# A change to a kernel

A Trainium2 kernel in raw Bass. Each change is traced through the code before it is run; then its result is given, and at the end why.

## The inputs

From the reference program:

~~~python
kernel_name = 'mk_xattn_ffn_d4_seqx_r8_c27f85'
~~~

The reference program's inputs, by name, type and shape:

~~~text
x: float32 [4, 512, 128]
ctx_768: float32 [4, 77, 96]
mask_BxS2_bf1: bool [4, 77]
L0_xattn_Wq: float32 [128, 1024]
L0_xattn_Wk: float32 [96, 1024]
L0_xattn_Wv: float32 [96, 1024]
L0_xattn_Wo: float32 [1024, 128]
L0_xattn_bo: float32 [128]
L0_ffn_gate_w: float32 [8, 128]
L0_ffn_w1: float32 [8, 128, 128]
L0_ffn_w2: float32 [8, 128, 128]
L0_ffn_w3: float32 [8, 128, 128]
L0_ffn_sw1: float32 [128, 128]
L0_ffn_sw2: float32 [128, 128]
L0_ffn_sw3: float32 [128, 128]
L0_ffn_expert_bias: float32 [8]
L1_xattn_Wq: float32 [128, 1024]
L1_xattn_Wk: float32 [96, 1024]
L1_xattn_Wv: float32 [96, 1024]
L1_xattn_Wo: float32 [1024, 128]
L1_xattn_bo: float32 [128]
L1_ffn_Wr: float32 [128, 8]
L1_ffn_norm_w: float32 [8, 128]
L1_ffn_Wg: float32 [8, 128, 256]
L1_ffn_Wu: float32 [8, 128, 256]
L1_ffn_Wd: float32 [8, 256, 128]
L1_ffn_f_norm: float32 [128]
L1_ffn_fWg: float32 [128, 64]
L1_ffn_fWu: float32 [128, 64]
L1_ffn_fWd: float32 [64, 128]
L2_xattn_g_norm: float32 [128]
L2_xattn_null_kv: float32 [2, 64]
L2_xattn_Wq: float32 [128, 1024]
L2_xattn_Wkv: float32 [96, 2048]
L2_xattn_Wout: float32 [1024, 128]
L2_xattn_g_out: float32 [128]
L2_ffn_gate_w: float32 [8, 128]
L2_ffn_lb_bias: float32 [8]
L2_ffn_expert_gate_w: float32 [8, 64, 128]
L2_ffn_expert_up_w: float32 [8, 64, 128]
L2_ffn_expert_down_w: float32 [8, 128, 64]
L2_ffn_shared_gate_w: float32 [128, 128]
L2_ffn_shared_up_w: float32 [128, 128]
L2_ffn_shared_down_w: float32 [128, 128]
L3_xattn_wq: float32 [128, 128]
L3_xattn_bq: float32 [128]
L3_xattn_wk: float32 [128, 96]
L3_xattn_bk: float32 [128]
L3_xattn_wv: float32 [128, 96]
L3_xattn_bv: float32 [128]
L3_xattn_wo: float32 [128, 128]
L3_xattn_bo: float32 [128]
L3_ffn_ln_gamma: float32 [128]
L3_ffn_ln_beta: float32 [128]
L3_ffn_router_w: float32 [8, 128]
L3_ffn_w12: float32 [8, 1024, 128]
L3_ffn_w3: float32 [8, 128, 512]
~~~

## The kernel

This version passes the check below. Parts that the changes do not touch are left out, as marked.

~~~python
from contextlib import ExitStack
import numpy as np
import concourse.bass as bass
from concourse import mybir
F32 = mybir.dt.float32
BF16 = mybir.dt.bfloat16
U8 = mybir.dt.uint8
I32 = mybir.dt.int32
ALU = mybir.AluOpType
ACT = mybir.ActivationFunctionType
AX = mybir.AxisListType
P = 128
B, S, D, CD, NK = 4, 512, 128, 96, 77
T = B * S // P
TPB = S // P
E = 8
# ... lines 17 to 23 left out
KEYS = [NK, NK, NK + 1, NK]
PER = [2, 1, 2, 16]
CHUNKS = [8, 8, 8, 1]
HALVES = [2, 1, 2, 2]
LAG = [2, 3, 2, 2]
GROUP = [2, 4, 2, 2]
PEEL = [2, 1, 2, 2]
SCALE = [64 ** -0.5, 128 ** -0.5, 64 ** -0.5, 8 ** -0.5]
KMAX = NK + 1
UNIT0 = [T * sum(HALVES[:l]) for l in range(4)]
PADV = 128
# ... lines 35 to 43 left out
C_ID, C_ONE, C_TRI, C_IOTA, C_BM, C_GO = 0, 128, 256, 384, 512, 528
# ... lines 45 to 64 left out
POW0 = [sum(POWS[:s]) for s in range(8)]
def fused_decoder_kernel(nc, x, ctxT, mask, consts, rows, aw, fw, ew, slots, made, out):
    with ExitStack() as ctx:
        def sb(name, shape, dt=F32):
            return ctx.enter_context(nc.sbuf_tensor(name, shape, dt))
        def sem(name):
            return ctx.enter_context(nc.semaphore(name))
# ... lines 72 to 76 left out
        KV = sb("KV", [P, 8, B * NK + 1])
        VB = sb("VB", [P, 8, 2 * PADV + 2 * KMAX])
# ... lines 79 to 89 left out
        CT = sb("CT", [CD, B * NK])
        CN = sb("CN", [P, C_END])
# ... lines 92 to 97 left out
        BMS = sb("BMS", [P, 16])
# ... lines 99 to 118 left out
        W9 = sb("W9", [P, T, EB])
        S9 = sb("S9", [P, T, EB])
        W2 = sb("W2", [P, 4, E])
        PS = ctx.enter_context(nc.psum_tensor("PS", [P, 8, 512], F32))
        ident = CN[:, C_ID:C_ID + P]
        ones = CN[:, C_ONE:C_ONE + P]
        before = CN[:, C_TRI:C_TRI + P]
        iota = CN[:, C_IOTA:C_IOTA + T * E].rearrange("p (t e) -> p t e", e=E)
        headmask = CN[:, C_BM:C_BM + 16]
        g_out = CN[:, C_GO:C_GO + P]
        g_norm, null_k, null_v, bq, bk, bv = (CN[:, C_COL + i:C_COL + i + 1] for i in range(6))
        spare = CN[:, C_SPARE:C_SPARE + 2 * T].rearrange("p (k t) -> p k t", k=2)
        gamma, beta = (FC[:, F3[n]:F3[n] + 1] for n in ("gamma", "beta"))
        x_in, const_in, stored = sem("x_in"), sem("const_in"), sem("stored")
        aw_in = [sem(f"aw_in{l}") for l in range(4)]
        fw_in = [sem(f"fw_in{l}") for l in range(4)]
# ... lines 135 to 140 stand in the diff
        score_ready, max_ready, sub_ready, exp_ready = sem("score_ready"), sem("max_ready"), sem("sub_ready"), sem("exp_ready")
        sum_ready, inv_ready, prob_ready = sem("sum_ready"), sem("inv_ready"), sem("prob_ready")
        pt_ready, pte_ready, out_ready, upd_done = sem("pt_ready"), sem("pte_ready"), sem("out_ready"), sem("upd_done")
        o_chain, o_eps, o_rstd = sem("o_chain"), sem("o_eps"), sem("o_rstd")
        zero_made, slots_clear, r_idx, scattered = sem("zero_made"), sem("slots_clear"), sem("r_idx"), sem("scattered")
        ws_in, xs_in, y_out = ([sem(f"{n}{k}") for k in range(2)] for n in ("ws_in", "xs_in", "y_out"))
        xs_blank, ids_set, ids_ready, rows_copied = sem("xs_blank"), sem("ids_set"), sem("ids_ready"), sem("rows_copied")
        xs_turned, xts_ready, y_made, ys_ready = sem("xs_turned"), sem("xts_ready"), sem("y_made"), sem("ys_ready")
        y_back = [sem(f"y_back{b}") for b in range(B)]
        x_acc = sem("x_acc")
        f_xn, f_xt, f_xta, f_gate = sem("f_xn"), sem("f_xt"), sem("f_xta"), sem("f_gate")
        r_chain, r_logit, r_exp, r_count, r_sums, r_done, wn_done = (
            sem("r_chain"), sem("r_logit"), sem("r_exp"), sem("r_count"), sem("r_sums"), sem("r_done"), sem("wn_done"))
        e_up, e_act, e_mul, e_down, e_acc = sem("e_up"), sem("e_act"), sem("e_mul"), sem("e_down"), sem("e_acc")
        t_in, t_up, t_act, t_mul, t_tr, t_ev, t_out, t_upd = (sem(n) for n in (
            "t_in", "t_up", "t_act", "t_mul", "t_tr", "t_ev", "t_out", "t_upd"))
        xres_done, bms_made = sem("xres_done"), sem("bms_made")
        block = ctx.enter_context(nc.Block())
        VB3 = VB[:, :, :].rearrange("p j n -> p (j n)")
        def gview(l):
            return G[:, 0:B * HEADS[l] * KEYS[l]].rearrange("p (b h k) -> p b h k", b=B, k=KEYS[l])
        def prview(l, i):
            return PR[:, i, 0:8 * KEYS[l]].rearrange("p (h k) -> p h k", k=KEYS[l])
# ... lines 164 to 178 left out
        def in_groups(eng, l, body):
            n, peel = GROUP[l], PEEL[l]
# ... lines 181 to 194 left out
        def outputs_written(l, k, e):
            n = 16 * SLOT_TILES[l]
            done = n * ((e - k) // 2 + 1) if isinstance(e, int) else n // 2 * (e - k + 2)
            return ROUND[l] * 16 * SLOT_TILES[1] * E // 2 + done
        def turn_at(l):
            return max(1, STEPS[l] - 2)
        def steps_of(l):
            return [(g, n, sum(GROUPS[l][:g]), c) for g, n in enumerate(GROUPS[l]) for c in range(HID[l])]
        def at(start, n):
            return slice(start, start + n) if isinstance(start, int) else bass.ds(start, n)
        def before_by(l, ph, n):
            return (ph - n) % GROUP[l]
        def last(t):
            return isinstance(t, int) and t == T - 1
        def batch_of(t):
            return t // TPB
        def windows(l, r, m):
            wide = PER[l] * KEYS[l]
            return [(j, PADV + r - j * wide) for j in range(CHUNKS[l]) if r < (j + 1) * wide and j * wide < r + m]
        def rows_of(l, c):
            return min(P, 8 * KEYS[l] - P * c)
        def prep_counts(l):
# ... lines 217 to 222 stand in the diff
            sp.dma_start(CT[:, :], ctxT).then_inc(const_in, 16)
            sp.dma_start(CN[:, :], consts).then_inc(const_in, 16)
            sp.dma_start(BO[:, :], rows).then_inc(const_in, 16)
            sp.dma_start(MK[:, :], mask).then_inc(const_in, 16)
            sp.dma_start(AW[:, :], aw[0]).then_inc(aw_in[0], 16)
            sp.dma_start(X[:, :, :], x.rearrange("(t p) d -> p t d", p=P)).then_inc(x_in, 16)
            sp.dma_start(FA[:, 0:F0["end"]], fw[0]).then_inc(fw_in[0], 16)
            sp.dma_start(FB[:, :], fw[1]).then_inc(fw_in[1], 16)
            sp.dma_start(FC[:, :], fw[3]).then_inc(fw_in[3], 16)
            sp.wait_ge(zero_made, 1)
            for l in (1, 3):
                n = SLOT_TILES[l]
                sp.dma_start(slots[l].rearrange("(e p j) d -> p e (j d)", p=P, j=n),
                             XS[:, 0, 0:n, :].rearrange("p j d -> p (j d)").unsqueeze(1).to_broadcast([P, E, n * ROW])).then_inc(slots_clear, 16)
                sp.dma_start(made[l].rearrange("(p n) d -> p n d", p=P),
                             XS[:, 0, 0, 0:D].unsqueeze(1).to_broadcast([P, 2 * T, D])).then_inc(slots_clear, 16)
# ... lines 239 to 265 left out
            def outputs_back(l):
                for q in range(2):
                    sp.wait_ge(y_out[q], 16 * SLOT_TILES[1] * E // 2 + 16 * SLOT_TILES[3] * E // 2 * ROUND[l])
# ... lines 269 to 272 left out
            for l in (1, 2):
                sp.wait_ge(p_mm, PREP0[l])
                sp.dma_start(AW[:, :], aw[l]).then_inc(aw_in[l], 16)
            sp.wait_ge(t_upd, T)
# ... lines 277 to 279 left out
            sp.wait_ge(p_mm, PREP0[3])
# ... lines 281 to 289 left out
        def _(pe):
            mm = nc.tensor.matmul
            def prep(l, between):
                k, g, v, vw = prep_counts(l)
                n0 = PREP0[l]
                pe.wait_ge(aw_in[l], 16)
                if l == 0:
                    pe.wait_ge(const_in, 64)
                slot = [n0]
                def bank():
                    wait(pe, p_ev, slot[0] - 1)
                    slot[0] += 1
                    return 6 + (slot[0] - 1) % 2
                wide = 1024 if l < 3 else P
                for j in range(k):
                    bk_ = bank()
                    mm(PS[:, bk_, 0:B * NK], AW[0:CD, j * P:(j + 1) * P], CT[:, :], start=True, stop=True).then_inc(p_mm, 1)
                if l < 3:
                    dh = P // PER[l]
                    for h in range(g):
                        j, r = h // PER[l], dh * (h % PER[l])
                        if h == 0:
                            pe.wait_ge(p_ev, n0 + k)
                            if l == 2:
                                pe.wait_ge(null_in, 1)
                        bk_ = bank()
                        n = B * NK + (l == 2)
                        mm(PS[:, bk_, 0:n], AW[r:r + dh, 2048 + j * P:2048 + (j + 1) * P], KV[r:r + dh, j, 0:n],
                           start=True, stop=True).then_inc(p_mm, 1)
                between()
# ... lines 320 to 325 stand in the diff
                    for hf in range(HALVES[l]):
                        for part in ([0, 1, 2, 3], [4]):
                            bk_ = bank()
                            for c in part:
                                m = rows_of(l, c)
                                r = 8 * KEYS[l] * hf + P * c
                                ws = windows(l, r, m) if l < 3 else [(0, r)]
                                for n, (j, col) in enumerate(ws):
                                    lhs = VB[:, j, col:col + m] if l < 3 else VB3[:, col:col + m]
                                    op = mm(PS[0:m, bk_, (c % 4) * P:(c % 4 + 1) * P], lhs,
                                            AW[:, w0 + j * P:w0 + (j + 1) * P], start=(n == 0), stop=(n == len(ws) - 1))
                            op.then_inc(p_mm, 1)
            def attention(l):
                H, K8 = HALVES[l], 8 * KEYS[l]
                t0, u0 = T * l, UNIT0[l]
                lag = LAG[l]
                pe.wait_ge(p_ev, PREP0[l + 1])
                if l == 2:
                    pe.wait_ge(mask_made, 1)
                if l == 3:
                    pe.wait_ge(gk_done, B)
# ... lines 347 to 357 left out
                def scores(t, ph, hf):
# ... lines 359 to 368 left out
                    g = gview(l).rearrange("p b h k -> p b (h k)")[:, batch_of(t), (hf * K8):(hf * K8) + K8]
# ... lines 370 to 405 left out
                def body(t, ph):
                    nxt, old = (ph + 1) % 2, before_by(l, ph, lag)
# ... lines 408 to 432 left out
                for t in range(T - lag, T):
                    for hf in range(H):
                        transpose_p(t, t % GROUP[l], hf, lambda: pe.wait_ge(xtb_ready, t0 + T))
                        project(t, t % GROUP[l], hf)
# ... lines 437 to 448 left out
                    for j in range(TPB):
                        t = b * TPB + j
                        op = mm(PS[:, 4 + b % 2, j * P:(j + 1) * P], RW[:, 0, t, 0:D], ident, is_transpose=True, start=True, stop=True)
                    op.then_inc(f_xt, 1)
                    if b:
                        gates(b - 1)
                gates(B - 1)
            def router(l):
                if l in (1, 3):
                    m = RT[:, 5, :, :].rearrange("p t e -> p (t e)")
                    pe.wait_ge(r_count, l)
                    mm(PS[:, 0, 0:T * E], before, m, start=True, stop=True)
                    mm(PS[:, 1, 0:T * E], ones, m, start=True, stop=True).then_inc(r_sums, 1)
                if l == 2:
                    pe.wait_ge(r_count, 2)
# ... lines 464 to 470 stand in the diff
                    if g == 0:
                        pe.wait_ge(t_in, t + 1)
                    wait(pe, t_mul, n - 1)
                    q = (par * 3 + g) % 2
                    mm(PS[:, 2 * q, 0:384], XTB[:, par, :], FA[:, F0["up"] + g * 768:F0["up"] + g * 768 + 384], start=True, stop=True)
                    mm(PS[:, 2 * q + 1, 0:384], XTB[:, par, :], FA[:, F0["up"] + g * 768 + 384:F0["up"] + g * 768 + 768],
                       start=True, stop=True).then_inc(t_up, 1)
                def turn(t, par, g):
                    n = t * 3 + g
                    q = (par * 3 + g) % 2
                    pe.wait_ge(t_mul, n + 1)
                    wait(pe, t_ev, n)
                    for k in range(3):
                        op = mm(PS[:, 4, k * P:(k + 1) * P], HS[:, q, k * P:(k + 1) * P], ident, is_transpose=True, start=True, stop=True)
                    op.then_inc(t_tr, 1)
# ... lines 486 to 534 left out
                            pe.wait_ge(e_acc, q0 + b * Q + o - 1)
                        for j in range(TPB):
                            op = mm(PS[:, 4 + o % 2, j * P:(j + 1) * P], HS[lo:hi, n % 2, j * P:(j + 1) * P],
                                    fbuf[lo:hi, fo["down"] + c * P:fo["down"] + (c + 1) * P],
                                    start=(j == 0), stop=True, skip_group_check=True)
                        op.then_inc(e_down, 1)
                with pe.Fori(0, B) as b:
                    for n in range(N):
                        up(b, n)
                        if n:
                            down(b, n - 1)
                    down(b, N - 1)
                    pe.wait_ge(e_mul, n0 + (b + 1) * N)
                    pe.wait_ge(e_acc, q0 + (b + 1) * Q)
            def sparse_experts(l):
                G, N, H = len(GROUPS[l]), STEPS[l], HID[l]
# ... lines 551 to 556 stand in the diff
                    for g, n in enumerate(GROUPS[l]):
                        for j in range(n):
                            op = mm(PS[:, 6 + (g if G == 2 else k), j * P:(j + 1) * P], XS[:, k, sum(GROUPS[l][:g]) + j, 0:D], ident,
                                    is_transpose=True, start=True, stop=True)
                    op.then_inc(xs_turned, 1)
                def up(e, k, n):
                    g, tiles, before, c = steps[n]
                    q = (k * N + n) % 2
                    if n == 0:
                        pe.wait_ge(xts_ready, E * r + e + 1)
                        pe.wait_ge(ws_in[k], 16 * (E // 2 * r + (e - k) // 2 + 1) if isinstance(e, int) else 8 * (e - k) + 16 * (E // 2 * r + 1))
                    wait(pe, e_mul, n0 + e * N + n - 1)
                    rhs = XTS[:, k, before * P:(before + tiles) * P]
                    mm(PS[:, q, 0:tiles * P], WS[:, k, c * P:(c + 1) * P], rhs, start=True, stop=True)
                    mm(PS[:, 2 + q, 0:tiles * P], WS[:, k, (H + c) * P:(H + c + 1) * P], rhs, start=True, stop=True).then_inc(e_up, 1)
                def down(e, k, n):
# ... lines 573 to 579 left out
                                WS[:, k, (2 * H + c) * P:(2 * H + c + 1) * P],
                                start=(c == 0 and j == 0), stop=(c == H - 1), skip_group_check=True)
                    if c == H - 1:
                        op.then_inc(y_made, 1)
                def pair(e0):
                    more = not (isinstance(e0, int) and e0 == E - 2)
                    for k in range(2):
                        for n in range(N):
                            up(e0 + k, k, n)
                            if n == turn_at(l) and (k == 0 or more):
                                turn(e0 + k + 1, 1 - k)
                            if n:
                                down(e0 + k, k, n - 1)
                            elif k:
                                down(e0, 0, N - 1)
                    down(e0 + 1, 1, N - 1)
# ... lines 596 to 601 stand in the diff
                if l < 3:
                    prep(l + 1, lambda: router(l))
                else:
                    router(l)
                if l == 0:
                    experts0()
                if l in (1, 2):
# ... lines 609 to 614 stand in the diff
            def prep(l):
                k, g, v, vw = prep_counts(l)
                slot = [PREP0[l]]
                def bank():
                    slot[0] += 1
                    act.wait_ge(p_mm, slot[0])
                    return 6 + (slot[0] - 1) % 2
                bkv = [bk, bv] if l == 3 else [0.0, 0.0]
                def take(dst, src, bias):
                    if l == 3:
                        return A(dst, src, ACT.Identity, bias=bias)
                    return A(dst, src, ACT.Copy)
                if l > 0:
                    act.wait_ge(vb_ready, B * l)
                for j in range(k):
                    b_ = bank()
                    take(KV[:, j, 0:B * NK], PS[:, b_, 0:B * NK], bkv[0]).then_inc(p_ev, 1)
                for h in range(g):
                    b_ = bank()
                    o = 1 if l == 2 else 0
                    dst = gview(l)[:, :, h, o:o + NK]
                    src = PS[:, b_, 0:B * NK].rearrange("p (b k) -> p b k", k=NK)
                    if l == 2:
                        A(dst, src, ACT.Copy, scale=gcol[:, 0:1])
                        A(gview(l)[:, :, h, 0:1], PS[:, b_, B * NK:B * NK + 1].unsqueeze(1).to_broadcast([P, B, 1]),
                          ACT.Copy, scale=gcol[:, 0:1]).then_inc(p_ev, 1)
                    else:
                        A(dst, src, ACT.Copy, scale=float(SCALE[l])).then_inc(p_ev, 1)
# ... lines 643 to 648 stand in the diff
                        A(VW[:, b, hf * 5:hf * 5 + 4, :], PS[:, b_, :].rearrange("p (c d) -> p c d", d=D), ACT.Copy).then_inc(p_ev, 1)
                        b_ = bank()
                        m = rows_of(l, 4)
                        A(VW[0:m, b, hf * 5 + 4, :], PS[0:m, b_, 0:D], ACT.Copy).then_inc(p_ev, 1)
            def attention(l):
                H = HALVES[l]
                t0, u0 = T * l, UNIT0[l]
                def x_out(t, par):
                    act.wait_ge(xt_ready, t0 + t + 1)
                    if l < 3:
                        wait(act, score_ready, u0 + (t - 1) * H)
                    else:
                        wait(act, q_ready, t - 1)
                    A(XTB[:, par, :], PS[:, 5, P:2 * P], ACT.Copy).then_inc(xtb_ready, 1)
                def q_out(t, par):
                    act.wait_ge(q_ready, t + 1)
# ... lines 665 to 671 left out
                def expo(t, ph, hf):
                    u = t * H + hf
                    act.wait_ge(sub_ready, u0 + u + 1)
                    p = prview(l, ph * H + hf)
                    A(p, p, ACT.Exp).then_inc(exp_ready, 1)
                x_out(0, 0)
                if l == 3:
                    q_out(0, 0)
                lag = LAG[l]
                def body(t, ph):
                    nxt = (ph + 1) % 2
                    first = isinstance(t, int) and t == 0
                    for hf in range(H):
                        if not (isinstance(t, int) and t < lag):
                            p_out(t - lag, hf)
                        if hf == 0 and not last(t):
# ... lines 688 to 695 stand in the diff
            def front(l):
                if l == 3:
                    act.wait_ge(fw_in[3], 16)
                for b in range(B):
                    act.wait_ge(f_xt, B * l + b + 1)
                    dst = XTA[:, b * S:(b + 1) * S]
                    if l == 3:
                        A(dst, PS[:, 4 + b % 2, :], ACT.Identity, bias=beta, scale=gamma).then_inc(f_xta, 1)
                    else:
                        A(dst, PS[:, 4 + b % 2, :], ACT.Copy).then_inc(f_xta, 1)
            def router(l):
                if l == 0:
                    act.wait_ge(f_gate, B)
                    A(RT[:, 0, :, :], PS[:, 3, 0:T * E].rearrange("p (t e) -> p t e", e=E), ACT.Exp, scale=-1.0).then_inc(r_exp, 1)
                else:
# ... lines 711 to 748 left out
            def sparse_experts(l):
# ... lines 750 to 752 left out
                def turned(e, k):
                    act.wait_ge(xs_turned, E * r + e + 1)
                    wait(act, e_up, n0 + (e - 1) * N)
                    for g, tiles in enumerate(GROUPS[l]):
                        before = sum(GROUPS[l][:g])
# ... lines 758 to 763 left out
                    op.then_inc(xts_ready, 1)
# ... lines 765 to 769 left out
                def output(e, k, n):
# ... lines 771 to 774 left out
                    wait(act, y_out[k], outputs_written(l, k, e - 2))
                    y0 = output_buffer(l, k, g)
                    A(YS[:, y0:y0 + tiles, :], PS[:, 4 + (k * G + g) % 2, 0:tiles * P].rearrange("p (j d) -> p j d", d=D), ACT.Copy).then_inc(ys_ready, 1)
                def pair(e0):
                    more = not (isinstance(e0, int) and e0 == E - 2)
                    for k in range(2):
                        for n in range(N):
                            gate(e0 + k, k, n)
                            if n == turn_at(l) and (k == 0 or more):
                                turned(e0 + k + 1, 1 - k)
                            if n:
                                output(e0 + k, k, n - 1)
                            elif k:
                                output(e0, 0, N - 1)
                    output(e0 + 1, 1, N - 1)
                turned(0, 0)
                in_expert_pairs(act, pair)
            act.wait_ge(const_in, 64)
# ... lines 793 to 798 stand in the diff
                router(l)
                if l < 3:
                    prep(l + 1)
                if l == 0:
                    experts0()
                if l in (1, 2):
# ... lines 805 to 810 stand in the diff
            def powers(l, stage):
                for n in range(POWS[stage]):
                    c = POW0[stage] + n
                    pool.wait_ge(var_ready, c + 1)
                    g.tensor_tensor(SM[:, 8 + n, :], SM[:, 6 + n, :], NH[:, :], ALU.pow).then_inc(pow_ready, 1)
            def prep(l):
                if l < 3:
                    wait(pool, p_ev, PREP0[l])
                    g.memset(VB[:, :, :], 0.0).then_inc(vb_zero, 1)
                    pool.wait_ge(vb_zero, l + 1)
                if l == 2:
                    pool.wait_ge(vb_ready, B * 2)
                    g.tensor_copy(KV[:, :, B * NK:B * NK + 1], null_k.unsqueeze(1).to_broadcast([P, 8, 1])).then_inc(null_in, 1)
                    pool.wait_ge(null_in, 1)
                    for hh in range(2):
                        r = 64 * hh
                        c = PADV + hh * KEYS[2]
                        g.tensor_copy(VB[r:r + 64, :, c:c + 1], CN[r:r + 64, C_COL + 2:C_COL + 3].unsqueeze(1).to_broadcast([64, 8, 1])).then_inc(null_in, 1)
                        pool.wait_ge(null_in, 2 + hh)
                if l == 1:
                    pool.wait_ge(fw_in[1], 16)
                    for o in (F1["g"], F1["u"]):
# ... lines 833 to 850 stand in the diff
                def normalise(t, ph, hf):
                    u = t * H + hf
                    q = (ph * H + hf) % 2
                    pool.wait_ge(inv_ready, u0 + u + 1)
                    p = prview(l, ph * H + hf)
                    g.tensor_tensor(p, p, RI[:, q, :].unsqueeze(2).to_broadcast([P, 8, KEYS[l]]), ALU.mult).then_inc(prob_ready, 1)
                def o_pow(t, par):
                    pool.wait_ge(o_eps, t + 1)
                    g.tensor_tensor(OR[:, par, :], OE[:, par, :], NH[:, 0:1], ALU.pow).then_inc(o_rstd, 1)
                def body(t, ph):
                    if l == 2 and not (isinstance(t, int) and t <= lag):
                        o_pow(t - lag - 1, (ph + 1) % 2)
                    for hf in range(H):
                        normalise(t, ph, hf)
                in_groups(pool, l, body)
# ... lines 866 to 887 left out
            def write_outputs(l):
                G, r = len(GROUPS[l]), ROUND[l]
                for e in range(E):
                    k = e % 2
                    pool.wait_ge(ids_ready, E * r + e + 1)
                    for n, tiles in enumerate(GROUPS[l]):
                        pool.wait_ge(ys_ready, GROUP0[l] + e * G + n + 1)
                        for j in range(tiles):
                            i = sum(GROUPS[l][:n]) + j
                            g.indirect_dma_start(made[l], bass.IndirectOffsetOnAxis(ap=ID[:, k, i:i + 1], axis=0),
                                                 YS[:, output_buffer(l, k, n) + j, :], None,
                                                 bounds_check=2 * NTOK - 1, oob_is_err=False).then_inc(y_out[k], 16)
            g.memset(XS[:, 0, :, :], 0.0).then_inc(xs_blank, 1)
            g.memset(NH[:, :], -0.5).then_inc(nh_made, 1)
            pool.wait_ge(nh_made, 1)
            pool.wait_ge(const_in, 64)
            pool.wait_ge(xs_blank, 1)
            g.tensor_scalar(XS[:, 0, :, D], CN[:, C_SPARE:C_SPARE + SLOT_TILES[3]], float(2 * NTOK), None, ALU.add).then_inc(zero_made, 1)
# ... lines 906 to 911 stand in the diff
                powers(l, 2 * l + 1)
                if l < 3:
                    prep(l + 1)
                if l == 0:
                    experts0()
# ... lines 917 to 922 stand in the diff
            links = [0]
            def link(op):
                links[0] += 1
                op.then_inc(r_chain, 1)
                dve.wait_ge(r_chain, links[0])
            def tt(o, a, b_, op):
                return v.tensor_tensor(o, a, b_, op)
            def ts(o, a, s1, s2, op0, op1=None):
                return v.tensor_scalar(o, a, s1, s2, op0, op1) if op1 is not None else v.tensor_scalar(o, a, s1, s2, op0)
            def deviations(stage):
                l = stage // 2
                dve.wait_ge(stats_done, T * (stage + 1))
                m0, m1, q0, q1 = (ST[:, :, i] for i in (1, 4, 2, 5))
                link(tt(SM[:, 1, :], m0, m1, ALU.add))
                link(tt(SM[:, 2, :], q0, q1, ALU.add))
# ... lines 938 to 956 left out
            def attention(l):
                H = HALVES[l]
                t0, u0 = T * l, UNIT0[l]
                K8 = 8 * KEYS[l]
# ... lines 961 to 964 left out
                def scored(q):
                    return PS[:, 2 * q:2 * q + 2, :].rearrange("p a n -> p (a n)")[:, 0:K8].rearrange("p (h k) -> p h k", k=KEYS[l])
# ... lines 967 to 970 left out
                def shift(t, ph, hf):
# ... lines 972 to 974 left out
                    v.tensor_tensor(prview(l, ph * H + hf), scored(q), MX[:, q, :].unsqueeze(2).to_broadcast([P, 8, KEYS[l]]),
# ... lines 976 to 1009 left out
                def body(t, ph):
                    first = isinstance(t, int) and t == 0
                    done = t - lag - 1
                    updating = not (isinstance(t, int) and done < 0)
                    for hf in range(H):
                        before_ = (t, ph, hf - 1) if hf else (t - 1, before_by(l, ph, 1), H - 1)
                        largest(t, ph, hf)
                        if hf or not first:
                            total(*before_)
                        shift(t, ph, hf)
                        if hf or not first:
                            invert(*before_)
                        if hf == 0 and not (isinstance(t, int) and t >= T - 2):
                            x_norm(t + 2, ph % 2)
                        if hf == 0 and updating:
                            begin_update(done, before_by(l, ph, lag + 1) % 2)
                        if hf == H - 1 and updating:
                            end_update(done, before_by(l, ph, lag + 1) % 2)
                in_groups(dve, l, body)
                total(T - 1, GROUP[l] - 1, H - 1)
                invert(T - 1, GROUP[l] - 1, H - 1)
                for t in range(T - lag - 1, T):
                    begin_update(t, t % 2)
                    end_update(t, t % 2)
            def front(l):
                if l == 2:
                    dve.wait_ge(x_acc, 2 * T)
# ... lines 1037 to 1057 stand in the diff
                for k, (val, oh) in enumerate(((13, 1), (14, 2))):
                    link(v.tensor_reduce(SM[:, val, :], src, AX.X, ALU.max))
                    link(tt(RT[:, 3, :, :], src, wide(SM[:, val, :]), ALU.is_equal))
                    link(v.scalar_tensor_tensor(out=RT[:, 3, :, :], in0=RT[:, 3, :, :], scalar=-16.0, in1=iota, op0=ALU.mult, op1=ALU.add))
                    link(v.tensor_reduce(SM[:, 15, :], RT[:, 3, :, :], AX.X, ALU.min))
                    link(tt(RT[:, oh, :, :], RT[:, 3, :, :], wide(SM[:, 15, :]), ALU.is_equal))
                    if k == 0:
                        link(v.scalar_tensor_tensor(out=RT[:, 4, :, :], in0=RT[:, 1, :, :], scalar=-3e38, in1=src, op0=ALU.mult, op1=ALU.add))
                        src = RT[:, 4, :, :]
            def places():
                v.tensor_tensor(RT[:, 5, :, :], RT[:, 1, :, :], RT[:, 2, :, :], ALU.add).then_inc(r_count, 1)
                link(v.memset(RC[:, :, 0:8, :], 0.0))
                dve.wait_ge(r_sums, counts[0] + 1)
                counts[0] += 1
                flat = PS[:, 1, 0:T * E].rearrange("p (t e) -> p t e", e=E)
                link(v.tensor_copy(RC[:, 0, 8:24, :], flat))
# ... lines 1074 to 1078 left out
            def slot_rows(l):
                cap = float(CAP[l])
# ... lines 1081 to 1088 left out
                link(v.scalar_tensor_tensor(out=RK[:, 2, :, :], in0=spare, scalar=float(E * CAP[l]), in1=RK[:, 2, :, :],
# ... lines 1090 to 1093 left out
            def router(l):
# ... lines 1095 to 1129 left out
                if l == 2:
# ... lines 1131 to 1150 left out
                    v.tensor_tensor(W9[:, :, 0:E], RT[:, 6, :, :], W2[:, 3, :].unsqueeze(1).to_broadcast([P, T, E]), ALU.mult).then_inc(r_done, 1)
# ... lines 1152 to 1169 left out
            def experts0():
# ... lines 1171 to 1181 left out
                def update(t, par):
                    dve.wait_ge(t_out, t + 1)
                    v.tensor_tensor(X[:, t, :], X[:, t, :], PS[:, 6 + par, 0:D], ALU.add).then_inc(t_upd, 1)
                    dve.wait_ge(t_upd, t + 1)
# ... lines 1186 to 1220 left out
            def sparse_experts(l):
                N, steps, n0 = STEPS[l], steps_of(l), SLOT0[l]
                r = ROUND[l]
                def numbers(e, k):
                    dve.wait_ge(xs_in[k], 16 * (E // 2 * r + (e - k) // 2 + 1) if isinstance(e, int) else 8 * (e - k) + 16 * (E // 2 * r + 1))
                    wait(dve, y_out[k], outputs_written(l, k, e - 2))
# ... lines 1227 to 1239 left out
                    dve.wait_ge(y_back[b], 16 * 2 * (r + 1))
                    for k in range(2):
                        for t in range(b * TPB, (b + 1) * TPB):
                            v.scalar_tensor_tensor(out=X[:, t, :], in0=RW[:, k, t, 0:D], scalar=RK[:, 3, k, t:t + 1],
                                                   in1=X[:, t, :], op0=ALU.mult, op1=ALU.add).then_inc(x_acc, 1)
                        dve.wait_ge(x_acc, a0 + (2 * b + k + 1) * TPB)
                    if l == 1:
                        for t in range(b * TPB, (b + 1) * TPB):
                            stats(t)
            dve.wait_ge(const_in, 64)
            v.memset(ONEB[:, :], 1.0)
            link(ts(MKF[:, :], MK[:, :], -NEG, NEG, ALU.mult, ALU.add))
            for h in range(8):
                op = v.tensor_copy(MB[:, :, h, :], MKF[:, :].rearrange("p (b k) -> p b k", k=KMAX))
            op.then_inc(mask_made, 1)
# ... lines 1255 to 1269 stand in the diff
                    experts0()
                if l in (1, 2):
                    experts(l)
                if l in (1, 3):
                    sparse_experts(l)
def kernel(**inputs):
    import concourse.bacc as bacc
    from concourse.bass_utils import run_bass_kernel_spmd
    a = {k: np.asarray(v) for k, v in inputs.items()}
    def cols(w):
        o = np.zeros((P, w.shape[1]), w.dtype)
        o[:w.shape[0]] = w
        return o
    def chunks(w):
        return w.reshape(-1, P, w.shape[1]).transpose(1, 0, 2).reshape(P, -1)
# ... lines 1285 to 1319 left out
        np.eye(P, dtype=f), np.ones((P, P), f), (i[:, None] < i[None, :]).astype(f),
        np.broadcast_to(np.tile(np.arange(E, dtype=f), T), (P, P)),
# ... lines 1322 to 1328 left out
    data = {"x": a["x"].reshape(NTOK, D), "ctxT": a["ctx_768"].reshape(B * NK, CD).T, "mask": mask,
# ... lines 1330 to 1346 left out
~~~

## The check

Each version is built for the chip and then run in the instruction-level simulator with its race detector on. The run must end, and the outputs must be finite and agree with the reference within bounds. A version can fail by a data race, a semaphore race, a deadlock, NaN or inf, wrong values, a read of memory that it has not written, or a refusal by the build. The simulator fills memory that was never written with NaN and refuses most reads of bytes that still belong to an earlier tile. The race detector takes semaphore waits and drains, with what follows from them, as order. Queue order serves between TensorE's matmuls and transposes, except in the row-tile case below; on another engine it does not order a compute instruction's write after an earlier compute instruction's read, whatever the distance. It also counts as data races, when nothing orders them, two engines on one PSUM bank and 32-partition quadrant, reads included; two matmuls from different row tiles of one tiling mode into one bank and quadrant; and two Pool instructions in which different Q7 cores both read or both write the same 16 partitions, the cores being counted from each operand's start partition. A wait on an engine's compute instruction covers its earlier compute instructions. Most reads of SBUF or PSUM bytes last written under another tensor's name are refused, padding included.

## Change 1, to the kernel above

~~~diff
--- before.py
+++ after.py
@@ -135,6 +135,7 @@
         zeroed, mask_made, nh_made = sem("zeroed"), sem("mask_made"), sem("nh_made")
         stats_done, var_ready, pow_ready, rstd_ready = sem("stats_done"), sem("var_ready"), sem("pow_ready"), sem("rstd_ready")
         p_mm, p_ev, vb_ready = sem("p_mm"), sem("p_ev"), sem("vb_ready")
+        half_copied = sem("half_copied")
         vb_zero, null_in, gk_done = sem("vb_zero"), sem("null_in"), sem("gk_done")
         xn_ready, xt_ready, xtb_ready = sem("xn_ready"), sem("xt_ready"), sem("xtb_ready")
         q_ready, qtb_ready = sem("q_ready"), sem("qtb_ready")
@@ -217,6 +218,8 @@
             k = CHUNKS[l]
             g = HEADS[l] if l < 3 else 0
             return k, g, k, B * HALVES[l] * 2
+        def values_made(l):
+            return PREP0[l] + sum(prep_counts(l)[:3])
         PREP0 = [sum(sum(prep_counts(m)) for m in range(l)) for l in range(5)]
         @block.sync
         def _(sp):
@@ -320,6 +323,17 @@
                 for j in range(v):
                     bk_ = bank()
                     mm(PS[:, bk_, 0:B * NK], AW[0:CD, wide + j * P:wide + (j + 1) * P], CT[:, :], start=True, stop=True).then_inc(p_mm, 1)
+            def project_values(l):
+                k, g, v, vw = prep_counts(l)
+                slot = [PREP0[l] + k + g + v]
+                if l == 1:
+                    pe.wait_ge(t_upd, T)
+                if l == 2:
+                    pe.wait_ge(xts_ready, E)
+                def bank():
+                    pe.wait_ge(p_ev, slot[0] - 1)
+                    slot[0] += 1
+                    return 6 + (slot[0] - 1) % 2
                 w0 = 3072 if l < 3 else 384
                 for b in range(B):
                     pe.wait_ge(vb_ready, B * l + b + 1)
@@ -464,7 +478,7 @@
                     m = RT[:, 5:7, :, :].rearrange("p a t e -> p (a t e)")
                     mm(PS[:, 0, 0:2 * T * E], ones, m, start=True, stop=True).then_inc(r_sums, 1)
             def experts0():
-                pe.wait_ge(p_ev, PREP0[2])
+                pe.wait_ge(p_ev, values_made(1))
                 pe.wait_ge(r_done, 1)
                 def up(t, par, g):
                     n = t * 3 + g
@@ -551,6 +565,8 @@
                 steps, r = steps_of(l), ROUND[l]
                 n0, g0 = SLOT0[l], GROUP0[l]
                 pe.wait_ge(r_done, l + 1)
+                if l == 1:
+                    pe.wait_ge(p_ev, values_made(2))
                 def turn(e, k):
                     pe.wait_ge(xs_in[k], 16 * (E // 2 * r + (e - k) // 2 + 1) if isinstance(e, int) else 8 * (e - k) + 16 * (E // 2 * r + 1))
                     wait(pe, xts_ready, E * r + e)
@@ -596,6 +612,7 @@
                 turn(0, 0)
                 in_expert_pairs(pe, pair)
             prep(0, lambda: None)
+            project_values(0)
             for l in range(4):
                 attention(l)
                 front(l)
@@ -609,6 +626,8 @@
                     experts(l)
                 if l in (1, 3):
                     sparse_experts(l)
+                if l < 3:
+                    project_values(l + 1)
         @block.scalar
         def _(act):
             A = nc.scalar.activation
@@ -643,6 +662,12 @@
                 for j in range(v):
                     b_ = bank()
                     take(KV[:, 1 if l == 3 else j, 0:B * NK], PS[:, b_, 0:B * NK], bkv[1]).then_inc(p_ev, 1)
+            def project_values(l):
+                slot = [values_made(l)]
+                def bank():
+                    slot[0] += 1
+                    act.wait_ge(p_mm, slot[0])
+                    return 6 + (slot[0] - 1) % 2
                 for b in range(B):
                     for hf in range(HALVES[l]):
                         b_ = bank()
@@ -688,8 +713,12 @@
                             x_out(t + 1, nxt)
                         if l == 3 and (hf == 1 or first) and not last(t) and not (first and hf == 1):
                             q_out(t + 1, nxt)
-                        expo(t, ph, hf)
+                        if hf:
+                            expo(t, ph, hf - 1)
+                        elif not first:
+                            expo(t - 1, before_by(l, ph, 1), H - 1)
                 in_groups(act, l, body)
+                expo(T - 1, GROUP[l] - 1, H - 1)
                 for t in range(T - lag, T):
                     for hf in range(H):
                         p_out(t, hf)
@@ -793,6 +822,7 @@
             A(gcol[:, 0:1], g_norm, ACT.Copy, scale=float(SCALE[2])).then_inc(zeroed, 1)
             act.wait_ge(zeroed, 1)
             prep(0)
+            project_values(0)
             for l in range(4):
                 attention(l)
                 front(l)
@@ -805,6 +835,8 @@
                     experts(l)
                 if l in (1, 3):
                     sparse_experts(l)
+                if l < 3:
+                    project_values(l + 1)
         @block.gpsimd
         def _(pool):
             g = nc.gpsimd
@@ -833,18 +865,34 @@
                         w = FB[:, o:o + P]
                         g.tensor_scalar(w, w, FB[:, F1["norm"] + E:F1["norm"] + EB], None, ALU.mult).then_inc(wn_done, 1)
                 if l == 3:
-                    pool.wait_ge(p_ev, PREP0[3] + 2)
+                    g.tensor_scalar(BMS[:, :], headmask, float(SCALE[3]), None, ALU.mult).then_inc(bms_made, 1)
+                    pool.wait_ge(bms_made, 1)
+                    pool.wait_ge(p_ev, PREP0[3] + 1)
                     for b in range(B):
-                        if b:
-                            pool.wait_ge(p_mm, PREP0[3] + 2 + b * HALVES[3] * 2)
+                        g.tensor_tensor(gview(3)[:, b, :, :], KV[:, 0, b * NK:(b + 1) * NK].unsqueeze(1).to_broadcast([P, 16, NK]),
+                                        BMS[:, :].unsqueeze(2).to_broadcast([P, 16, NK]), ALU.mult).then_inc(gk_done, 1)
+            def value_blocks(l):
+                pool.wait_ge(p_ev, values_made(l))
+                for b in range(B):
+                    if b:
+                        pool.wait_ge(p_mm, values_made(l) + b * HALVES[l] * 2)
+                    if l < 3:
+                        for hh in range(PER[l]):
+                            dh = P // PER[l]
+                            r = dh * hh
+                            c = PADV + hh * KEYS[l] + (l == 2)
+                            op = g.tensor_copy(VB[r:r + dh, :, c:c + NK], KV[r:r + dh, :, b * NK:(b + 1) * NK])
+                            if hh < PER[l] - 1:
+                                halves[0] += 1
+                                op.then_inc(half_copied, 1)
+                                pool.wait_ge(half_copied, halves[0])
+                        op.then_inc(vb_ready, 1)
+                        pool.wait_ge(vb_ready, B * l + b + 1)
+                    else:
                         g.tensor_tensor(VB3[:, 0:16 * NK].rearrange("p (h k) -> p h k", k=NK),
                                         KV[:, 1, b * NK:(b + 1) * NK].unsqueeze(1).to_broadcast([P, 16, NK]),
                                         headmask.unsqueeze(2).to_broadcast([P, 16, NK]), ALU.mult).then_inc(vb_ready, 1)
-                    g.tensor_scalar(BMS[:, :], headmask, float(SCALE[3]), None, ALU.mult).then_inc(bms_made, 1)
-                    pool.wait_ge(bms_made, 1)
-                    for b in range(B):
-                        g.tensor_tensor(gview(3)[:, b, :, :], KV[:, 0, b * NK:(b + 1) * NK].unsqueeze(1).to_broadcast([P, 16, NK]),
-                                        BMS[:, :].unsqueeze(2).to_broadcast([P, 16, NK]), ALU.mult).then_inc(gk_done, 1)
+            halves = [0]
             def attention(l):
                 H, lag = HALVES[l], LAG[l]
                 u0 = UNIT0[l]
@@ -906,6 +954,7 @@
             g.tensor_copy(RW[:, :, :, D], spare).then_inc(ids_set, 1)
             pool.wait_ge(ids_set, 1)
             prep(0)
+            value_blocks(0)
             for l in range(4):
                 powers(l, 2 * l)
                 attention(l)
@@ -917,6 +966,8 @@
                 if l in (1, 3):
                     scatter(l)
                     write_outputs(l)
+                if l < 3:
+                    value_blocks(l + 1)
         @block.vector
         def _(dve):
             v = nc.vector
@@ -1037,21 +1088,6 @@
                 with dve.Fori(0, T) as t:
                     v.tensor_scalar(RW[:, 0, t, 0:D], X[:, t, :], SM[:, 0, at(t, 1)], SM[:, 10, at(t, 1)],
                                     ALU.subtract, ALU.mult).then_inc(f_xn, 1)
-            def prep(l):
-                k, gh, nv, vw = prep_counts(l)
-                dve.wait_ge(vb_zero, l + 1)
-                if l == 2:
-                    dve.wait_ge(null_in, 3)
-                dve.wait_ge(p_ev, PREP0[l] + k + gh + nv)
-                for b in range(B):
-                    if b:
-                        dve.wait_ge(p_mm, PREP0[l] + k + gh + nv + b * HALVES[l] * 2)
-                    for hh in range(PER[l]):
-                        dh = P // PER[l]
-                        r = dh * hh
-                        c = PADV + hh * KEYS[l] + (l == 2)
-                        op = v.tensor_copy(VB[r:r + dh, :, c:c + NK], KV[r:r + dh, :, b * NK:(b + 1) * NK])
-                    op.then_inc(vb_ready, 1)
             def wide(a):
                 return a.unsqueeze(2).to_broadcast([P, T, E])
             def top2(src):
@@ -1255,15 +1291,12 @@
             dve.wait_ge(x_in, 16)
             with dve.Fori(0, T) as t:
                 stats(t)
-            prep(0)
             for l in range(4):
                 deviations(2 * l)
                 attention(l)
                 deviations(2 * l + 1)
                 front(l)
                 router(l)
-                if l < 2:
-                    prep(l + 1)
                 if l == 1:
                     residual()
                 if l == 0:
~~~

### Trace

1. Hunks in order.
 - New semaphore `half_copied`.
 - `values_made(l)` = `PREP0[l]` + k + g + v.
 - PE: the VW half of `prep` becomes `project_values(l)`, on banks 6/7, `p_mm`, `p_ev` and `vb_ready`.
 - PE `experts0` waits `values_made(1)`, and `sparse_experts(1)` waits `values_made(2)`.
 - PE calls `project_values(0)` early, and `project_values(l+1)` after the experts.
 - ACT: the same split, writing VW.
 - ACT attention: `expo` runs one unit late, with a trailing call.
 - Pool: `prep(3)` keeps only BMS and G. `value_blocks(l)` fills VB for every l.
 - DVE: `prep` and its calls go.

2. Do the counts agree? PE starts at `slot = [PREP0[l] + k + g + v]`, waits `p_ev` at slot-1, and picks bank `6 + old % 2`. ACT starts at `values_made(l)`, increments, waits `p_mm` at values_made+1, and picks `6 + (slot-1) % 2`. The bank is the same. The PE wait before the second VW bank is `p_ev >= values_made`, and from then on the other bank was freed one slot earlier: slot n needs slot n-2 evacuated, and n-1 evacuations are awaited. The last index is `PREP0[l+1]`, which `attention(l)` awaits. This closes.

3. Banks 6/7 around experts0. Its output goes to `PS[:, 6 + par, 0:D]`, read by DVE `update`. On entry PE waits `values_made(1)`, so ACT has left both banks. At exit `project_values(1)` waits `t_upd, T`, so DVE has left them. The old `PREP0[2]` there would have been a cycle, and the hunk replaces it.

4. Banks 6/7 around sparse_experts(1). `turn` writes `6 + (g if G == 2 else k)`, and ACT `turned` evacuates it, then increments `xts_ready`. With ROUND 0, all E experts give `xts_ready` = E = 8, which `project_values(2)` awaits. Entry awaits `values_made(2)`. For l = 3, experts(2) lies between; its printed `down` uses 4 + o%2, while the banks of its `up` are left out. `sparse_experts(3)` follows attention(3), which awaited `PREP0[4]`.

5. VB on Pool, l = 0. `memset` of VB gives `vb_zero`, which Pool waits on. `value_blocks(0)` waits `p_ev >= values_made(0)`, so KV holds v. For b = 0, hh = 0, it copies partitions 0..63 into columns 128..204 and increments `half_copied` to 1, which is awaited. For hh = 1, r = 64, columns 205..281, `vb_ready` 1, awaited. The Q7 cores count from the operand's start partition, so the half at 64 uses other cores than the memset did; the check counts such Pool pairs as data races unless something, such as a completion wait, orders them. Every such pair has one: `vb_zero`, `half_copied` or `vb_ready`.
 - b = 1 also waits `p_mm >= values_made + 4`, so PE has read the old block. b = 3 waits values_made + 12.
 - Operands are F32 SBUF on Pool, with no PSUM operand.

6. l = 1 and l = 2. PER[1] = 1, so there is no half wait and one `vb_ready` per b. The running `halves` reaches 4 after l = 0 and 8 after l = 2, Pool incrementing and waiting alone. For l = 2 the null column at PADV + 78·hh is written in `prep(2)`, each with its `null_in` wait, and copies start one column later. `prep(2)` waits `vb_ready` 8 = 2B, supplied by value_blocks(0) and (1), the latter earlier on Pool's queue. `prep(l+1)`'s memset waits `p_ev >= PREP0[l+1]`, so PE has finished reading VB.

7. KV reuse. ACT `prep(l)` writes KV after `vb_ready >= B*l`, so Pool has copied every earlier v. v stays in KV through the experts; no printed line writes it before the next `prep`. AW: SP reloads only at `p_mm >= PREP0[l]`, reached after `project_values(l-1)`, so its value columns survive.

8. l = 3. Pool waits `PREP0[3] + 1`: CHUNKS[3] = 1, so KV[:,0] is out. It writes G; PE's attention(2) reads of G precede that `p_mm` in PE order. value_blocks(3) waits both chunks, writes `VB3[:, 0:1232]`, and then waits `p_mm` +4, +8, +12. VB was last read by project_values(2), earlier in that chain. Here there is no `vb_ready` wait on Pool, but PE waits it before the `p_mm` that Pool awaits.

9. Is there a cycle through SP? SP waits `p_mm, PREP0[2]` before `t_upd, T`; experts0 needs from SP fw[0], loaded at the start, and, for `values_made(1)`, aw[1], loaded before that wait, so that closes. Next, `sp.wait_ge(p_mm, PREP0[3])` is now met only after sparse_experts(1), since project_values(2) follows it. If the slot and weight streams of l = 1 were issued after that wait, this would deadlock. The three lines between `t_upd` and that wait, and the nine after it, are left out. `outputs_back` is written as a function of l, which fits one call on each side, but this is not printed. It stays the open risk.

10. Late `expo`, sequence with H = 2. At t = 0 hf 0 there is none; at hf 1, expo(0,0); at t = 1 hf 0, `expo(t-1, before_by(l, ph, 1), 1)` is (0,1). In the middle, t = 7 hf 0 gives (6,1). After the loop comes (T-1, H-1), with T = 16 and PR group index GROUP-1. For l = 1, H = 1, t = 1 gives (0,0) at phase ph-1 mod 4. Each unit appears once, in order, so `exp_ready` still counts units.

11. Does the delay close a loop? DVE runs `largest(u)`, `total(u-1)`, `shift(u)`, and `total(u-1)` needs exp(u-1), now at ACT step u behind `p_out(t-2, hf)` and `x_out(t+1)`.
 - x_out(t+1) needs x_norm(t+1), made in DVE body t-1, and `score_ready` t·H, the scores before t. Those need sub of units two back, already past.
 - p_out(t-2,hf) needs PE's transpose of tile t-2, whose exp lies at least three units back.
 - Could PE place scores(t+1,0) before that transpose? That score needs bank q freed by sub(t,0). With GROUP 2, shift(t,0) overwrites the PR slot of t-2, so it must already follow the transpose of (t-2,0). Such an order would have hung the earlier version too. The shift wait itself is left out.
 - l = 1: lag 3, GROUP 4; scores(t+1) needs only sub(t-1), which depends on ACT step t-1.
 - l = 3: `q_out(t+1)` now precedes expo(t,0). Its q needs x_out(t+1), done at hf 0, and no exp of tile t in the printed lines.

12. Tail: the ACT trailing expo precedes p_out(T-lag..), and DVE's closing `total(T-1, ...)` receives its exponential. Pool normalise order is unchanged.

13. Removed DVE waits on `p_ev`, `p_mm`, `vb_zero` and `null_in`: VB now has Pool as its only writer. The printed DVE work that follows carries its own waits (`t_out`, `xs_in`, `y_out`, `y_back`), so nothing printed leaned on them.

14. Weighing. VB, KV, VW and banks 6/7 each have a closing wait, and no wrong index was found. The riskiest new access is Pool's copy into VB at partition 64, closed by `pool.wait_ge(half_copied, halves[0])`. The remaining doubt is SP's unprinted order around `PREP0[3]`, which would hang. The forecast is a pass, with deadlock as the leading alternative.

Verdict before the run: it passes the check (chance of passing: 69 in 100).

### Result

The version failed with a data race.

~~~text
RaceCondition: Serialization hazard (Pool instruction with Q7 core 4 reading SBUF partitions 64-79 then Pool instruction with Q7 core 0 reading SBUF partitions 64-79): the earlier instruction completes at semaphore $152 >= 256 and engine Pool has only waited for $152 >= 192 when the current instruction issues; two Q7 cores both reading, or both writing, the same 16 SBUF partitions at the same time can corrupt data and hang the Pool engine (seen on trn2 hardware). Make the Pool engine wait for the earlier instruction's completion before it issues the current one.
Earlier instruction:
I-6220 :  PL DMACopy out=[dt.float32@made1_set:[[128, 4096], [1, 128]]] in=[dt.float32@YS_set+384:[[1536, 128], [1, 128]], dt.int32@ID_set+3:[[10, 128], [1, 1]], R[Pool_val_4095_6218]] queue=qPoolDynamic mode=Copy oob_is_err=False cce_op=AluOpType.bypass single_packet=False ant_dge_precooked=False  update:S[y_out0]+=16
Current instruction:
I-6238 :  PL TensorCopy wait:S[half_copied]>=5 out=[dt.float32@VB_set+211151:[[3296, 64], [412, 8], [1, 77]]] in=[dt.float32@KV_set+158208:[[2472, 64], [309, 8], [1, 77]]]  update:S[vb_ready]++1
~~~

## Trying a fix

The earlier instruction is an indirect DMA of `write_outputs(1)`: Q7 core 4 reads partitions 64-79 of ID for it. The current one is the `hh` = 1 copy of `value_blocks(2)`, b = 0, after the fifth `half_copied`; it starts at partition 64, so core 0 reads 64-79 of KV. Each expert adds 16 * 4 = 64, and the four even experts bring `y_out0` to 256. Pool knows only 192: ACT `output` for e = 6 waits `outputs_written` for e = 4, and Pool waits its `ys_ready`. Nothing covers e = 6, nor e = 7 on `y_out1`. The change set this off by placing `value_blocks(l + 1)` on Pool after `write_outputs(l)`. Pool must await both full counts before the copies. The other printed value blocks, l = 1 and l = 3, start at partition 0 and need nothing.

~~~diff
--- before.py
+++ after.py
@@ -874,4 +874,7 @@
             def value_blocks(l):
                 pool.wait_ge(p_ev, values_made(l))
+                if l == 2:
+                    for q in range(2):
+                        pool.wait_ge(y_out[q], 16 * SLOT_TILES[1] * E // 2)
                 for b in range(B):
                     if b:
~~~

Both waits ask for 256, exactly what round 0 posts on each semaphore, and Pool has issued all those DMAs by then, so they cannot hang. The increments of round 1 of the outputs come later on Pool, after the waits. The scatter DMAs are likely covered through `xs_in`. What remains is a fault that this one hid in l = 2 or l = 3, such as SP's left-out order around `PREP0[3]`; that is the smaller weight. Chance of passing: 83 in 100.

The patched version passed the check.

The pass confirms that awaiting both `y_out` counts closes the race, without a hang; SP's order around `PREP0[3]` closes too. It is a cure, though not run on a chip. The waits stand before the hh = 0 copy, which gives up its overlap with the last transfers. "l = 1 and l = 3" omits l = 0: it also copies at partition 64, but before these transfers. That `xs_in` covers the scatters was a guess at left-out lines.

## Why change 1 failed

The check's own rule decides: two Pool instructions in which different Q7 cores read the same 16 partitions are a data race when nothing orders them, with the cores counted from each operand's start partition. Before the change these copies ran on DVE, so no Q7 core took part in them.

Harm to a chip is unclear (not run). The hazard is real on trn2, but the Trainium skill's DMA page has a pair of Q7 cores generate descriptors and SDMA engines move data, unlike the message's core 4; the awaited hh = 0 copy may also already cover the cores' share.

The trace in hindsight. Step 5 went wrong: "Every such pair has one: `vb_zero`, `half_copied` or `vb_ready`." It paired the copies at partition 64 only with the memset and with each other, and never set `value_blocks(2)` beside `write_outputs(1)`.

The printed loop shows `write_outputs(l)` directly before the new call. Its transfers increment only `y_out[k]`, and the failing `value_blocks` has no `y_out` wait. In the earlier kernel DVE ran these copies in `prep(2)`, before `sparse_experts(1)` and so before those transfers; the printed Pool work that followed the transfers started at partition 0.

Step 14 named this very copy as riskiest, but closed it with `half_copied`, which counts only copies.

Step 9's possible deadlock is not borne out: the patched version leaves the SP lines unchanged and passes.

To carry over. When instructions with an operand that starts at another partition than 0, such as 64, move onto Pool, list the Pool DMAs still in flight ahead of them as well as the compute instructions. Where different Q7 cores, as the check counts them, both read or both write the same 16 partitions, look for a wait on Pool, direct or through another engine's wait, that covers the DMA's full count.
